# A change to a kernel

A Trainium2 kernel in raw Bass. Each change is traced through the code before it is run; then its result is given, and at the end why.

## The inputs

From the reference program:

~~~python
kernel_name = 'mk_macaron_d2_jaxref_r8_67fc8e'
~~~

The reference program's inputs, by name, type and shape:

~~~text
L0_attn_x: float32 [4, 1024, 128]
L0_attn_W_k: float32 [128, 128]
L0_attn_W_v: float32 [128, 128]
L0_attn_W_o: float32 [128, 128]
L0_ffn_w1: float32 [128, 512]
L0_ffn_b1: float32 [512]
L0_ffn_w2: float32 [512, 128]
L0_ffn_b2: float32 [128]
L1_attn_ln_gamma: float32 [128]
L1_attn_ln_beta: float32 [128]
L1_attn_w_qkv: float32 [3072, 128]
L1_attn_w_out: float32 [128, 1024]
L1_attn_b_out: float32 [128]
L1_ffn_wqkv: float32 [2, 128, 1536]
L1_ffn_q_scale: float32 [2, 64]
L1_ffn_k_scale: float32 [2, 64]
L1_ffn_wo: float32 [2, 512, 128]
L1_ffn_ln_g: float32 [2, 128]
L1_ffn_ln_b: float32 [2, 128]
L1_ffn_w1: float32 [2, 128, 682]
L1_ffn_b1: float32 [2, 682]
L1_ffn_w2: float32 [2, 341, 128]
L1_ffn_b2: float32 [2, 128]
~~~

## The kernel

This version passes the check below. Parts that the changes do not touch are left out, as marked.

~~~python
from contextlib import ExitStack
import concourse.bass as bass
from concourse import mybir
import numpy as np
F32 = mybir.dt.float32
F32R = mybir.dt.float32r
BF16 = mybir.dt.bfloat16
ALU = mybir.AluOpType
ACT = mybir.ActivationFunctionType
AX = mybir.AxisListType
P = 128
B, S = 4, 1024
TPB = S // P
NT = B * TPB
EPS = 1e-5
BIG = -1e30
class Ctx:
    pass
def semaphores(nc, stack, first=100):
    made = []
    def sem(name):
        made.append(stack.enter_context(nc.semaphore(name, num=first + len(made))))
        return made[-1]
# ... lines 24 to 28 left out
        sem, clear = semaphores(nc, st, first=200)
# ... lines 30 to 63 left out
def gelu_ffn(nc, c, w1_d, b1_d, w2_d, b2_d):
# ... lines 65 to 69 left out
    with ExitStack() as st:
        def sb(name, shape, dt=F32):
            return st.enter_context(nc.sbuf_tensor(c.fresh(name), shape, dt))
# ... lines 73 to 81 left out
        sem, clear = semaphores(nc, st)
# ... lines 83 to 100 left out
        with nc.Block() as block:
            @block.gpsimd
            def _(pool):
# ... lines 104 to 106 left out
                bias = half_b2[:].rearrange("p (g e) -> p g e", g=1).broadcast_to([P, G, P])
# ... lines 108 to 111 left out
            def _(dve):
# ... lines 113 to 118 left out
                def sums(i):
                    dve.wait_ge(down_ready, i + 1)
                    dve.wait_ge(x_b2_ready, i + 1)
                    dve.scalar_tensor_tensor(c.X[:, bass.ds(i * G, G), :].rearrange("p g e -> p (g e)"), down[:, 0, :], 0.5,
                                             x_b2[:].rearrange("p g e -> p (g e)"),
                                             ALU.mult, ALU.add).then_inc(x_ready, 1)
                dve.sem_inc(x_ready, 1)
# ... lines 126 to 136 left out
            def _(pe):
                pe.wait_ge(weights, 64)
                def turn(i):
                    pe.wait_ge(xn_ready, i * G + G)
                    for j in range(G):
                        m = pe.transpose(tr[:, 0, j * P:(j + 1) * P], xn[:, j, :], c.ident[:])
                    m.then_inc(tr_ready, 1)
# ... lines 144 to 165 left out
            def _(act):
                act.wait_ge(weights, 64)
                act.sem_inc(hid_ready, CH)
                act.preload_act_table(ACT.Gelu)
                with act.Fori(0, STEPS) as i:
                    for k in range(CH):
                        up = (up0, up1)[k // 2]
                        act.wait_ge(up_ready, i * CH + k + 1)
# ... lines 174 to 230 stand in the diff
                    sp.dma_start(wk[:], wk_d).then_inc(loaded, 16)
# ... lines 232 to 251 stand in the diff
                        for t in range(TPB):
                            m = pe.matmul(c.slots[0][:, t // 4, (t % 4) * P:(t % 4 + 1) * P],
# ... lines 254 to 260 stand in the diff
                        m.then_inc(qT_ready, 1)
# ... lines 262 to 275 stand in the diff
                    dve.wait_ge(loaded, 80)
                    dve.scalar_tensor_tensor(merged[:], c.slots[2][:, 0, 0:P], SCALE, block_mask[:], ALU.mult, ALU.mult)\
# ... lines 278 to 447 stand in the diff
            turned = sem("turned")
            cT_ready = sem("cT_ready")
            y_ready = sem("y_ready")
            x_ready = sem("x_ready")
            cT = [oT[:, 512 * k:512 * k + 512] for k in range(2)]
            G = 4
            with nc.Block() as block:
# ... lines 455 to 472 left out
                def _(act):
                    for i in range(NT // G):
# ... lines 475 to 477 left out
                        act.activation(cT[i % 2], c.slots[i % 2][:, 0, :], ACT.Copy).then_inc(cT_ready, 1)
                @block.vector
                def _(dve):
                    for i in range(NT // G):
                        xs = c.X[:, i * G:(i + 1) * G, :].rearrange("p t d -> p (t d)")
                        dve.wait_ge(y_ready, i + 1)
                        dve.tensor_tensor(xs, c.slots[2 + i % 2][:, 0, :], xs, ALU.add).then_inc(x_ready, 1)
            clear()
def local_layers(nc, c, d):
    HEADS, D, WIN = 8, 64, 64
    PAIRS = HEADS // 2
    LONE = 4
# ... lines 490 to 494 left out
    JOBS = ["next t1", "tq0", "tq1", "tq2", "tq3", "s0", "s1", "s2", "s3", "next qk0", "pt0", "pt1", "pt2", "pt3",
            "o0", "o1", "o2", "o3", "t2", "next v0", "next qk1", "hc", "next v1", "next qk2", "t3", "next v2",
            "next qk3", "up0", "next v3", "up1", "up2", "down"]
    flat = "p a n -> p (a n)"
# ... lines 499 to 501 left out
        return c.slots[JOBS.index(job if job in JOBS else "next " + job) % 4]
    with ExitStack() as st:
        def sb(name, shape, dt=F32):
            return st.enter_context(nc.sbuf_tensor(c.fresh(name), shape, dt))
# ... lines 506 to 515 left out
        centre = sb("centre", [P, P])
# ... lines 517 to 520 left out
        sq = [sb(f"sq{k}", [P, 1024]) for k in range(2)]
# ... lines 522 to 550 left out
        with ExitStack() as st2:
            sem, clear = semaphores(nc, st2)
            h_ready = sem("h_ready")
            loaded = sem("loaded")
# ... lines 555 to 576 left out
        sem, clear = semaphores(nc, st)
        w_qk_loaded = sem("w_qk_loaded")
        w_loaded = sem("w_loaded")
# ... lines 580 to 587 left out
        sq_ready = sem("sq_ready")
# ... lines 589 to 591 left out
        v_ready = sem("v_ready")
        v_out = sem("v_out")
        v_carried = sem("v_carried")
        norm_ready = sem("norm_ready")
# ... lines 596 to 601 left out
        s_ready = sem("s_ready")
# ... lines 603 to 610 left out
        o_ready = sem("o_ready")
# ... lines 612 to 695 left out
                    def values(u, j):
                        if u is FIRST and j >= 2:
                            pe.wait_ge(turn_ready, 3 * (j - 2) + 3)
                        pe.matmul(slot(f"v{j}")[:, 0, :], hT[:, j * P:(j + 1) * P], w_v[:], start=True, stop=True)\
                            .then_inc(v_ready, 1)
# ... lines 701 to 833 left out
                    def values(u, j):
                        if j == 0:
                            act.activation(v_mix[64:P, 0, :], v_mix[64:P, G, :], ACT.Copy).then_inc(v_carried, 1)
                        act.wait_ge(v_ready, G * u + j + 1)
                        own = slot(f"v{j}")[:, 0, :]
                        act.activation(v_mix[0:64, j, :], own[0:64, :], ACT.Copy).then_inc(v_out, 1)
                        if j == G - 1:
                            act.wait_ge(v_carried, u + 1)
                        act.activation(v_mix[64:P, j + 1, :], own[64:P, :], ACT.Copy).then_inc(v_out, 1)
                        act.activation(v[:, j, :], own, ACT.Copy).then_inc(v_out, 1)
                    def norms(u):
                        act.wait_ge(norm2_ready, G * u + G + 2)
                        act.activation(norm[:], norm2[:], ACT.Sqrt).then_inc(norm_ready, 1)
# ... lines 847 to 1049 left out
def normalised_columns(nc, c, dst, gain=None, shift=None, twice=False, loaded=None):
# ... lines 1051 to 1055 left out
        sem, clear = semaphores(nc, st)
# ... lines 1057 to 1089 left out
def causal_attention(nc, c, gain_d, shift_d, w_d, wo_d, bias_d):
    HEADS, D = 16, 64
    PAIRS = HEADS // 2
    UNITS = B * PAIRS
    JOBS = 2 * TPB
    WIDE = JOBS // 2
    USES = JOBS - WIDE // 2
    RING = 8
    T_LAG, PV_LAG = 3, 7
    AHEAD = PV_LAG + 1
    PROJECT = {8: (0,), 9: (1,), 10: (2,), 11: (3,), 12: (4,), 13: (5,)}
    PARTS = (0, 2, 4, 8, 12)
    HALF = S // 2
    flat = "p a n -> p (a n)"
# ... lines 1104 to 1106 left out
        unit, n = n // JOBS, n % JOBS
        return unit * USES + (n if n < WIDE else WIDE + (n - WIDE) // 2)
    with ExitStack() as st:
        def sb(name, shape, dt=F32):
            return st.enter_context(nc.sbuf_tensor(c.fresh(name), shape, dt))
        gain = sb("gain", [P, 1])
        shift = sb("shift", [P, 1])
        bias = sb("bias", [P, P])
        xT = sb("xT", [P, NT * P])
        w = sb("w_qkv", [P, 3, P])
        wo = sb("w_out", [P, P])
# ... lines 1118 to 1126 left out
        inv = sb("inv", [P, JOBS])
        oT = sb("oT", [P, S])
        turn = c.slots[2]
# ... lines 1130 to 1132 left out
            loaded = sem("loaded")
# ... lines 1134 to 1141 left out
        sem, clear = semaphores(nc, st)
        w_loaded = sem("w_loaded")
        wo_loaded = sem("wo_loaded")
        x_ready = sem("x_ready")
        p_ready = sem("p_ready")
        hi_ready = sem("hi_ready")
        lo_ready = sem("lo_ready")
        xv_ready = sem("xv_ready")
        v_ready = sem("v_ready")
        s_ready = sem("s_ready")
        max_ready = sem("max_ready")
        e_ready = sem("e_ready")
        inv_ready = sem("inv_ready")
# ... lines 1155 to 1158 left out
        o_ready = sem("o_ready")
        oT_ready = sem("oT_ready")
# ... lines 1161 to 1164 left out
        with nc.Block() as block:
# ... lines 1166 to 1174 left out
            def _(pe):
# ... lines 1176 to 1192 left out
                def scores(u, n, k, first=False):
                    i, h = tile_of(n), n % 2
                    if n % JOBS < 2:
                        unit = u + n // JOBS
                        pe.wait_ge(lo_ready, PARTS[4] * (unit + 1))
                        pe.wait_ge(v_ready, 2 * unit + h + 1)
                    if not (first and n < 2):
                        pe.wait_ge(e_ready, JOBS * u + n - 1)
                    qi = q[k][h][:, i * P:(i + 1) * P]
                    for bank in range(i // 4 + 1):
                        lo, hi = bank * 512, min((i + 1) * P, bank * 512 + 512)
                        out = c.slots[h][:, bank, 0:hi - lo]
                        pe.matmul(out, qi, k_hi[k][h][:, lo:hi], start=True, stop=False)
                        if bank == i // 4:
                            pe.matmul(c.slots[h][:, bank, hi - lo - P:hi - lo], c.ident_bf[:], c.causal[:],
                                      start=False, stop=False, skip_group_check=True)
                        m = pe.matmul(out, qi, k_lo[k][h][:, lo:hi], start=False, stop=True)
                    m.then_inc(s_ready, 1)
                def transpose(u, n, first=False):
                    r = n % RING
                    pe.wait_ge((scaled_dve, scaled_act)[n % 2], TPB * u + n // 2 + 1)
                    for bank, at, tiles in pieces(n):
                        if not (first and bank_uses(n) == 0):
                            pe.wait_ge(eT_out[bank], USES * u + bank_uses(n))
                        for t in range(tiles):
                            m = pe.transpose(turn[:, bank, t * P:(t + 1) * P], e[r][:, (at + t) * P:(at + t + 1) * P], c.ident[:])
                        m.then_inc(turned[bank], 1)
                def values(u, n, k):
                    i = tile_of(n)
                    if n == 1:
                        pe.wait_ge(x_ready, u + 1)
                    for bank in range(2):
                        pe.wait_ge(eT_out[bank], USES * u + bank_uses(n) + 1)
                    for t in range(i + 1):
                        for h in range(2):
                            m = pe.matmul(o[64 * h:64 * h + 64, i // 4, (i % 4) * P:(i % 4 + 1) * P],
                                          v[k][:, t, 64 * h:64 * h + 64], eT[(n - 1 + h) % RING][:, t * P:(t + 1) * P],
                                          start=(t == 0), stop=(t == i), skip_group_check=True)
                    if i == 0:
                        m.then_inc(o_ready, 1)
# ... lines 1233 to 1259 left out
            def _(dve):
                def low_part(u, m, k):
                    cols = slice(m % 2 * HALF, (m % 2 + 1) * HALF)
                    dve.wait_ge(hi_ready, PARTS[4] * u + PARTS[m + 1])
                    for h in range(2):
                        rows, others = slice(64 * h, 64 * h + 64), slice(64 - 64 * h, P - 64 * h)
# ... lines 1266 to 1273 left out
                def tick(u, n, k):
# ... lines 1275 to 1280 left out
                    last = n - 1
# ... lines 1282 to 1284 left out
                    if last >= 0:
# ... lines 1286 to 1288 left out
                        if last % 2 == 0:
                            dve.wait_ge(inv_ready, JOBS * u + last + 1)
                            part = e[last % RING][:, 0:(tile_of(last) + 1) * P]
# ... lines 1292 to 1315 left out
            def _(act):
                def project_out(u, m, k):
                    cols = slice(m % 2 * HALF, (m % 2 + 1) * HALF)
                    act.wait_ge(p_ready, 6 * u + m + 1)
                    if m >= 4:
                        act.activation(v[k][:, 4 * (m - 4):4 * (m - 3), :].rearrange("p t d -> p (t d)"), c.slots[m % 2][:, 1, :],
                                       ACT.Copy).then_inc(v_ready, 1)
                        return
                    for h in range(2):
                        rows, others = slice(64 * h, 64 * h + 64), slice(64 - 64 * h, P - 64 * h)
                        slot = c.slots[m % 2][rows, 1, :]
                        if m < 2:
                            act.activation(q[k][h][rows, cols], slot, ACT.Copy, scale=D ** -0.5).then_inc(hi_ready, 1)
                        else:
                            for out in (rows, others):
                                act.activation(k_hi[k][h][out, cols], slot, ACT.Copy).then_inc(hi_ready, 1)
                def tick(u, n, k):
                    i, h, col = tile_of(n), n % 2, n % JOBS
                    last = n - 1
# ... lines 1335 to 1339 left out
                    act.activation(e[n % RING][:, 0:(i + 1) * P], c.slots[h][:].rearrange(flat)[:, 0:(i + 1) * P], ACT.Exp,
                                   bias=nmax[:, col:col + 1], accum_out=total[:, col:col + 1]).then_inc(e_ready, 1)
                    if last > 0 and last % 2 == 1:
                        col = last % JOBS
                        act.wait_ge(inv_ready, JOBS * u + last + 1)
                        part = e[last % RING][:, 0:(tile_of(last) + 1) * P]
                        act.activation(part, part, ACT.Copy, scale=inv[:, col:col + 1]).then_inc(scaled_act, 1)
                def evacuate(u, n):
                    for bank, at, tiles in pieces(n):
                        if bank == 1:
                            act.wait_ge(turned[1], USES * u + bank_uses(n) + 1)
                            act.activation(eT[n % RING][:, at * P:(at + tiles) * P], turn[:, 1, 0:tiles * P],
                                           ACT.Copy).then_inc(eT_out[1], 1)
# ... lines 1353 to 1362 left out
            def _(pool):
                wide = bias[:].rearrange("p (t d) -> p t d", t=1).broadcast_to([P, NT, P])
                pool.tensor_tensor(c.X[:], c.X[:], wide, ALU.add).then_inc(x_ready, 1)
                with pool.Fori(0, UNITS) as u:
                    pool.wait_ge(p_ready, 6 * u + 6)
                    pool.tensor_copy(xv[:], xT[:, bass.ds((((u + 1) % UNITS) // PAIRS) * S, S)]).then_inc(xv_ready, 1)
        clear()
# ... lines 1370 to 1384 stand in the diff
    t = np.arange(S, dtype=np.float32)
    freqs = (t[:, None] * inv_freq[None, :]).astype(np.float64)
    growth = ((half + 0.4 * D) / (1.4 * D)).astype(np.float64)[None, :] ** ((t - S // 2) / (WIN // 2)).astype(np.float64)[:, None]
    both = [np.stack([8 * f * growth, f / growth], axis=1) for f in (np.cos(freqs), np.sin(freqs))]
    angles = np.stack([np.concatenate([both[0], both[0]], axis=2), np.concatenate([-both[1], both[1]], axis=2)], axis=1)
    angles = angles.astype(np.float32).reshape(TPB, P, 2, 2, D).transpose(1, 0, 2, 3, 4)
    r, k = np.arange(P)[:, None] % WIN, np.arange(2 * WIN)[None, :]
    second = np.arange(P)[:, None] >= WIN
    place = np.where(second, k, (k + WIN) % (2 * WIN))
    inside = (place >= r) & (place <= r + WIN)
    first = inside & (second | (place >= WIN))
# ... lines 1396 to 1405 stand in the diff
        sem, clear = semaphores(nc, st)
        loaded = sem("loaded")
        constants_ready = sem("constants_ready")
        with nc.Block() as block:
            @block.sync
            def _(sp):
                sp.dma_start(c.X[:], x_d.rearrange("(t p) d -> p t d", p=P)).then_inc(loaded, 16)
                sp.dma_start(c.ident[:], c.const["ident"]).then_inc(loaded, 16)
                sp.dma_start(future[:], c.const["causal"]).then_inc(loaded, 16)
            @block.vector
            def _(dve):
                dve.memset(c.eps[:], EPS).then_inc(constants_ready, 1)
                dve.wait_ge(loaded, 48)
                dve.tensor_copy(c.ident_bf[:], c.ident[:]).then_inc(constants_ready, 1)
                dve.tensor_copy(c.causal[:], future[:]).then_inc(constants_ready, 1)
        clear()
def store_x(nc, c, out_d):
    with ExitStack() as st:
        sem, clear = semaphores(nc, st)
        stored = sem("stored")
        with nc.Block() as block:
            @block.sync
            def _(sp):
                sp.dma_start(out_d.rearrange("(t p) d -> p t d", p=P), c.X[:]).then_inc(stored, 16)
                sp.wait_ge(stored, 16)
def open_ctx(nc, st, const):
    c = Ctx()
    c.const = const
    c.count = [0]
    c.X = st.enter_context(nc.sbuf_tensor("X", [P, NT, P], F32))
    c.ident = st.enter_context(nc.sbuf_tensor("ident", [P, P], F32))
    c.ident_bf = st.enter_context(nc.sbuf_tensor("ident_bf", [P, P], BF16))
    c.causal = st.enter_context(nc.sbuf_tensor("causal", [P, P], BF16))
# ... lines 1439 to 1441 left out
    c.second = st.enter_context(nc.sbuf_tensor("second", [P, NT], F32))
    c.rstd = st.enter_context(nc.sbuf_tensor("rstd", [P, NT], F32))
    c.eps = st.enter_context(nc.sbuf_tensor("eps", [P, 1], F32))
    c.slots = [st.enter_context(nc.psum_tensor(f"slot{k}", [P, 2, 512], F32)) for k in range(4)]
    def fresh(name):
        c.count[0] += 1
        return f"{name}_{c.count[0]}"
    c.fresh = fresh
# ... lines 1450 to 1460 stand in the diff
    half[:, :, 0, :hid], half[:, :, 1, :hid] = w1[:, :, :hid], w1[:, :, hid:]
    bias = np.zeros((n, 2, chunks * P), b1.dtype)
    bias[:, 0, :hid], bias[:, 1, :hid] = b1[:, :hid], b1[:, hid:]
    down = np.zeros((n, chunks * P, P), w2.dtype)
    down[:, :hid] = w2
    small = np.concatenate([ln_g[:, None], ln_b[:, None], bias.reshape(n, 2 * chunks, P)], axis=1).transpose(0, 2, 1)
    qk = np.stack([q_scale, k_scale], axis=1)
    scales = np.stack([qk, np.concatenate([qk[:, :, 32:], qk[:, :, :32]], axis=2)], axis=1)
    return {
# ... lines 1470 to 1474 left out
        "small": np.ascontiguousarray(small),
        "b2": np.ascontiguousarray(np.broadcast_to(b2[:, None, :], (n, P, P))),
        "scales": np.ascontiguousarray(np.broadcast_to(scales[:, None], (n, P, 2, 2, 64))),
    }
def macaron(nc, d, out_d):
    with ExitStack() as st:
        c = open_ctx(nc, st, {k[6:]: d[k] for k in d if k.startswith("const_")})
# ... lines 1482 to 1488 stand in the diff
        local_layers(nc, c, local)
        store_x(nc, c, out_d)
def kernel(**inputs):
    import concourse.bacc as bacc
    from concourse.bass_utils import run_bass_kernel_spmd
    a = {k: np.asarray(v) for k, v in inputs.items()}
    flipped = lambda m: np.ascontiguousarray(m.T)
    rows = lambda r: np.ascontiguousarray(np.broadcast_to(r, (P, r.shape[0])))
    causal_w, causal_wo = causal_layout(a["L1_attn_w_qkv"], a["L1_attn_w_out"])
    names = ["wqkv", "q_scale", "k_scale", "wo", "ln_g", "ln_b", "w1", "b1", "w2", "b2"]
    data = {
        "x": a["L0_attn_x"].reshape(NT * P, P),
# ... lines 1501 to 1507 stand in the diff
    data.update({"local_" + k: v for k, v in local_layout(*[a["L1_ffn_" + n] for n in names]).items()})
    data.update({"const_" + k: v for k, v in host_constants().items()})
    nc = bacc.Bacc("TRN2", target_bir_lowering=False, num_devices=1)
    arrays = {f"in_{k}_dram": np.ascontiguousarray(v) for k, v in data.items()}
    d = {k: nc.dram_tensor(f"in_{k}_dram", v.shape, mybir.dt.from_np(v.dtype), kind="ExternalInput").ap()
# ... lines 1513 to 1517 left out
~~~

## The check

Each version is built for the chip and then run in the instruction-level simulator with its race detector on. The run must end, and the outputs must be finite and agree with the reference within bounds. A version can fail by a data race, a semaphore race, a deadlock, NaN or inf, wrong values, a read of memory that it has not written, or a refusal by the build. The simulator fills memory that was never written with NaN and refuses most reads of bytes that still belong to an earlier tile. The race detector takes semaphore waits and drains, with what follows from them, as order. Queue order serves between TensorE's matmuls and transposes, except in the row-tile case below; on another engine it does not order a compute instruction's write after an earlier compute instruction's read, whatever the distance. It also counts as data races, when nothing orders them, two engines on one PSUM bank and 32-partition quadrant, reads included; two matmuls from different row tiles of one tiling mode into one bank and quadrant; and two Pool instructions in which different Q7 cores both read or both write the same 16 partitions, the cores being counted from each operand's start partition. A wait on an engine's compute instruction covers its earlier compute instructions. Most reads of SBUF or PSUM bytes last written under another tensor's name are refused, padding included.

## Change 1, to the kernel above

~~~diff
--- before.py
+++ after.py
@@ -174,57 +174,61 @@
                         act.activation(hid[:, k, :], up[:, k % 2, :], ACT.Gelu,
                                        bias=b1[:, k:k + 1]).then_inc(hid_ready, 1)
         clear()
-def distance_attention(nc, c, wk_d, wv_d, wo_d, rep_d, sel_d, masks_d):
+def distance_attention(nc, c, wk_d, wv_d, wo_d, sel_d):
     HEADS, D = 16, 8
     SCALE = float(np.float32(1) / np.sqrt(np.float32(D)))
     GROUP = 4
-    UNITS = B * HEADS // GROUP
-    JOBS = TPB * GROUP
-    AHEAD = 6
-    VALUES = {GROUP * t + 5 + 2 * half + (t + half == 0): (t, half) for t in range(TPB) for half in range(2)}
-    SIDES = {8: (0, 0), 12: (0, 1), 20: (1, 0), 24: (1, 1)}
+    GROUPS = HEADS // GROUP
+    JOBS = 2 * TPB * 2
+    RING = 3
+    E_RING = 8
+    V_LAG = 4
+    TURN = 4
+    ROWS = 36
+    flat = "p a n -> p (a n)"
+    def place(n):
+        return n // (2 * TPB), n // 2 % TPB, n % 2
     with ExitStack() as st:
         def sb(name, shape, dt=F32):
             return st.enter_context(nc.sbuf_tensor(c.fresh(name), shape, dt))
         wk = sb("wk", [P, P])
         wo_eff = sb("w_eff", [P, P])
-        xT = sb("xT", [P, NT * P])
-        sqT = sb("sqT", [P, NT * P])
         q_all = sb("q_all", [P, NT, HEADS, D])
-        bias_all = sb("bias_all", [P, NT, HEADS])
-        rep = [sb(f"rep{k}", [P, 2, P]) for k in range(2)]
-        sel = [sb(f"sel{k}", [P, 2, P]) for k in range(2)]
-        masks = sb("masks", [P, 8])
-        key_parts = sb("key_parts", [P, S], F32R)
+        q_hi = sb("q_hi", [P, NT * P], F32R)
+        q_lo = sb("q_lo", [P, NT * P], F32R)
+        n_hl = sb("n_hl", [P, NT * P], F32R)
         query = [[sb(f"query{k}{p}", [P, S], F32R) for p in range(2)] for k in range(2)]
-        keys = [[sb(f"keys{k}{j}", [P, S], F32R) for j in range(GROUP)] for k in range(2)]
+        keys = [[sb(f"keys{k}{p}", [P, S], F32R) for p in range(2)] for k in range(2)]
         v = [sb(f"v{k}", [P, TPB, GROUP, 32]) for k in range(2)]
-        bias = [sb(f"bias{k}", [P, TPB, GROUP]) for k in range(2)]
-        e = [sb(f"e{r}", [P, S]) for r in range(2 * GROUP)]
         oT = sb("oT", [P, S])
-        inv = sb("inv", [P, TPB, GROUP])
+        inv = sb("inv", [P, 2, 4, GROUP])
         ctx_all = sb("ctx_all", [P, NT, P])
-        flat = "p a n -> p (a n)"
         with ExitStack() as st2:
             sem, clear = semaphores(nc, st2, first=150)
             loaded = sem("loaded")
             q_ready = sem("q_ready")
             q_out = sem("q_out")
             qT_ready = sem("qT_ready")
-            sqT_ready = sem("sqT_ready")
+            hi_ready = sem("hi_ready")
+            lo_ready = sem("lo_ready")
             sq_ready = sem("sq_ready")
             norm_ready = sem("norm_ready")
-            bias_ready = sem("bias_ready")
+            norm_hi_ready = sem("norm_hi_ready")
+            norm_lo_ready = sem("norm_lo_ready")
             cross_ready = sem("cross_ready")
             merged_ready = sem("merged_ready")
             eff_ready = sem("eff_ready")
             eff_out = sem("eff_out")
-            v_clear = sem("v_clear")
-            wv = st2.enter_context(nc.sbuf_tensor(c.fresh("wv"), [P, P], F32))
-            wo = st2.enter_context(nc.sbuf_tensor(c.fresh("wo"), [P, P], F32))
-            block_mask = st2.enter_context(nc.sbuf_tensor(c.fresh("block_mask"), [P, P], F32))
-            merged = st2.enter_context(nc.sbuf_tensor(c.fresh("merged"), [P, P], F32))
-            sq = e[0]
+            cleared = sem("cleared")
+            def sb2(name, shape, dt=F32):
+                return st2.enter_context(nc.sbuf_tensor(c.fresh(name), shape, dt))
+            xT = sb2("xT", [P, NT * P])
+            wv = sb2("wv", [P, P])
+            wo = sb2("wo", [P, P])
+            block_mask = sb2("block_mask", [P, P])
+            sel = sb2("sel", [P, HEADS])
+            merged = sb2("merged", [P, P])
+            sq = [sb2(f"sq{k}", [P, S]) for k in range(2)]
             with nc.Block() as block:
                 @block.sync
                 def _(sp):
@@ -232,20 +236,32 @@
                     sp.dma_start(wv[:], wv_d).then_inc(loaded, 16)
                     sp.dma_start(wo[:], wo_d).then_inc(loaded, 16)
                     sp.dma_start(block_mask[:], c.const["block_mask"]).then_inc(loaded, 16)
-                    sp.dma_start(masks[:], masks_d).then_inc(loaded, 16)
+                    sp.dma_start(sel[:], sel_d).then_inc(loaded, 16)
             normalised_columns(nc, c, xT)
             with nc.Block() as block:
                 @block.gpsimd
                 def _(pool):
                     for k in range(2):
-                        pool.memset(v[k][:], 0.0).then_inc(v_clear, 1)
-                    pool.wait_ge(v_clear, 2)
+                        pool.memset(v[k][:], 0.0).then_inc(cleared, 1)
+                        for p in range(2):
+                            pool.memset(query[k][p][:].bitcast(F32), 1.0).then_inc(cleared, 1)
+                            pool.memset(keys[k][p][:].bitcast(F32), 1.0).then_inc(cleared, 1)
+                    pool.wait_ge(cleared, 10)
                     for k in range(2):
-                        pool.memset(v[k][:, :, :, D:D + 1], 1.0).then_inc(v_clear, 1)
+                        pool.memset(v[k][:, :, :, D:D + 1], 1.0).then_inc(cleared, 1)
                 @block.tensor
                 def _(pe):
                     pe.wait_ge(loaded, 80)
                     pe.matmul(c.slots[2][:, 0, 0:P], wv[:], wk[:], start=True, stop=True).then_inc(cross_ready, 1)
+                    def norms(b):
+                        pe.wait_ge(sq_ready, b + 1)
+                        if b:
+                            pe.wait_ge(norm_hi_ready, b)
+                            pe.wait_ge(norm_lo_ready, b)
+                        for half in range(2):
+                            m = pe.matmul(c.slots[2][0:HEADS, half, :], sel[:], sq[b % 2][:, half * 512:half * 512 + 512],
+                                          start=True, stop=True)
+                        m.then_inc(norm_ready, 1)
                     for b in range(B):
                         if b:
                             pe.wait_ge(q_out, b)
@@ -254,7 +270,8 @@
                                           xT[:, (b * TPB + t) * P:(b * TPB + t + 1) * P], wk[:], start=True, stop=True)
                         m.then_inc(q_ready, 1)
                         if b:
-                            pe.wait_ge(sqT_ready, b)
+                            pe.wait_ge(sq_ready, b)
+                            pe.wait_ge(lo_ready, b)
                         for half in range(2):
                             m = pe.matmul(c.slots[1][:, half, :], wk[:], xT[:, b * S + half * 512:b * S + half * 512 + 512],
                                           start=True, stop=True)
@@ -262,14 +279,27 @@
                         if b == 0:
                             pe.wait_ge(merged_ready, 1)
                             pe.matmul(c.slots[3][:, 0, 0:P], merged[:], wo[:], start=True, stop=True).then_inc(eff_ready, 1)
+                        if b:
+                            norms(b - 1)
+                    norms(B - 1)
                 @block.scalar
                 def _(act):
+                    def norm_out(b):
+                        act.wait_ge(norm_ready, b + 1)
+                        act.activation(n_hl[0:HEADS, b * S:(b + 1) * S], c.slots[2][0:HEADS].rearrange(flat),
+                                       ACT.Copy).then_inc(norm_hi_ready, 1)
                     for b in range(B):
                         act.wait_ge(q_ready, b + 1)
                         act.activation(q_all[:, b * TPB:(b + 1) * TPB, :, :].rearrange("p t h d -> p (t h d)"),
                                        c.slots[0][:].rearrange(flat), ACT.Copy).then_inc(q_out, 1)
                         act.wait_ge(qT_ready, b + 1)
-                        act.activation(sqT[:, b * S:(b + 1) * S], c.slots[1][:].rearrange(flat), ACT.Square).then_inc(sqT_ready, 1)
+                        act.activation(q_hi[:, b * S:(b + 1) * S], c.slots[1][:].rearrange(flat), ACT.Copy).then_inc(hi_ready, 1)
+                        if b >= 2:
+                            act.wait_ge(norm_ready, b - 1)
+                        act.activation(sq[b % 2][:], c.slots[1][:].rearrange(flat), ACT.Square).then_inc(sq_ready, 1)
+                        if b:
+                            norm_out(b - 1)
+                    norm_out(B - 1)
                 @block.vector
                 def _(dve):
                     dve.wait_ge(cross_ready, 1)
@@ -278,170 +308,154 @@
                        .then_inc(merged_ready, 1)
                     dve.wait_ge(eff_ready, 1)
                     dve.tensor_copy(wo_eff[:], c.slots[3][:, 0, 0:P]).then_inc(eff_out, 1)
+                    def norm_low(b):
+                        cols = slice(b * S, (b + 1) * S)
+                        dve.wait_ge(norm_hi_ready, b + 1)
+                        dve.tensor_tensor(n_hl[32:32 + HEADS, cols], c.slots[2][0:HEADS].rearrange(flat),
+                                          n_hl[0:HEADS, cols].bitcast(F32), ALU.subtract).then_inc(norm_lo_ready, 1)
                     for b in range(B):
-                        tiles = slice(b * TPB, (b + 1) * TPB)
-                        rows = q_all[:, tiles, :, :].rearrange("p t h d -> p (t h d)")
-                        dve.wait_ge(q_out, b + 1)
+                        cols = slice(b * S, (b + 1) * S)
+                        dve.wait_ge(hi_ready, b + 1)
+                        dve.wait_ge(sq_ready, b + 1)
+                        dve.tensor_tensor(q_lo[:, cols], c.slots[1][:].rearrange(flat), q_hi[:, cols].bitcast(F32),
+                                          ALU.subtract).then_inc(lo_ready, 1)
                         if b:
-                            dve.wait_ge(norm_ready, b)
-                        dve.tensor_tensor(sq[:], rows, rows, ALU.mult).then_inc(sq_ready, 1)
-                        dve.wait_ge(sq_ready, b + 1)
-                        dve.tensor_reduce(bias_all[:, tiles, :].rearrange("p t h -> p (t h)"),
-                                          sq[:].rearrange("p (g d) -> p g d", d=D), AX.X, ALU.add).then_inc(norm_ready, 1)
-                    dve.wait_ge(norm_ready, B)
-                    dve.tensor_scalar(bias_all[:], bias_all[:], -SCALE, None, ALU.mult).then_inc(bias_ready, 1)
+                            norm_low(b - 1)
+                    norm_low(B - 1)
             clear()
         with ExitStack() as st2:
             sem, clear = semaphores(nc, st2)
-            w_loaded = sem("w_loaded")
-            p_ready = sem("p_ready")
-            step_dve = sem("step_dve")
-            p_out = sem("p_out")
-            sides_ready = sem("sides_ready")
+            stacked = sem("stacked")
             v_ready = sem("v_ready")
             s_ready = sem("s_ready")
             e_ready = sem("e_ready")
             o_ready = sem("o_ready")
-            o_out = sem("o_out")
+            oT_out = sem("oT_out")
             oT_ready = sem("oT_ready")
             inv_ready = sem("inv_ready")
             ctx_ready = sem("ctx_ready")
+            DMAS = 10 * GROUP
+            e = [st2.enter_context(nc.sbuf_tensor(c.fresh(f"e{r}"), [P, S], F32)) for r in range(E_RING)]
+            def over_units(engine, unit, rest=None):
+                for g in range(GROUPS):
+                    unit(0, g, first=(g == 0))
+                with engine.Fori(1, B - 1) as b:
+                    for g in range(GROUPS):
+                        unit(b, g)
+                for g in range(GROUPS):
+                    unit(B - 1, g, last=(g == GROUPS - 1))
             with nc.Block() as block:
                 @block.sync
                 def _(sp):
-                    def load(u, k):
-                        sp.dma_start(rep[k][:], rep_d[bass.ds(u % 4, 1)].rearrange("a p c m -> (a p) c m")).then_inc(w_loaded, 16)
-                        sp.dma_start(sel[k][:], sel_d[bass.ds(u % 4, 1)].rearrange("a p c m -> (a p) c m")).then_inc(w_loaded, 16)
-                    load(0, 0)
-                    with sp.Fori(0, UNITS // 2) as i:
-                        for k in range(2):
-                            sp.wait_ge(p_ready, 4 * i + 2 * k + 2)
-                            load(2 * i + k + 1, 1 - k)
+                    def stack(b, g, first=False, last=False):
+                        k, cols = g % 2, bass.ds(b * S, S)
+                        if not first and not (isinstance(b, int) and b == 0 and g == 1):
+                            sp.wait_ge(s_ready, JOBS * (GROUPS * b + g - 1))
+                        for j in range(GROUP):
+                            to, head = 64 * (j % 2), GROUP * g + j
+                            q_to, k_to = query[k][j // 2], keys[k][j // 2]
+                            hi, lo = (part[D * head:D * head + D, cols].bitcast(F32) for part in (q_hi, q_lo))
+                            for part, (for_q, for_k) in enumerate(((hi, hi), (lo, hi), (hi, lo), (lo, lo))):
+                                at = to + part * D
+                                sp.dma_start(q_to[at:at + D, :].bitcast(F32), for_q).then_inc(stacked, 16)
+                                sp.dma_start(k_to[at:at + D, :].bitcast(F32), for_k).then_inc(stacked, 16)
+                            norms = n_hl[head:head + 33:32, cols].bitcast(F32)
+                            sp.dma_start(q_to[to + 32:to + 34, :].bitcast(F32), norms).then_inc(stacked, 16)
+                            sp.dma_start(k_to[to + 34:to + 36, :].bitcast(F32), norms).then_inc(stacked, 16)
+                    over_units(sp, stack)
                 @block.gpsimd
                 def _(pool):
-                    def rows(u, k):
-                        tiles = bass.ds((u // 4 % B) * TPB, TPB)
-                        pool.tensor_copy(v[k][:, :, :, 0:D], q_all[:, tiles, bass.ds(u % 4 * GROUP, GROUP), :]).then_inc(v_ready, 1)
-                        pool.tensor_copy(bias[k][:], bias_all[:, tiles, bass.ds(u % 4 * GROUP, GROUP)]).then_inc(v_ready, 1)
-                    rows(0, 0)
-                    with pool.Fori(0, UNITS // 2) as i:
-                        for k in range(2):
-                            pool.wait_ge(o_ready, 2 * i + k + 1)
-                            rows(2 * i + k + 1, 1 - k)
+                    def rows(b, g, first=False, last=False):
+                        k, tiles = g % 2, bass.ds(b * TPB, TPB)
+                        if not first and not (isinstance(b, int) and b == 0 and g == 1):
+                            pool.wait_ge(o_ready, 2 * (GROUPS * b + g - 1))
+                        pool.tensor_copy(v[k][:, :, :, 0:D], q_all[:, tiles, GROUP * g:GROUP * g + GROUP, :]).then_inc(v_ready, 1)
+                    over_units(pool, rows)
                 @block.tensor
                 def _(pe):
-                    def sides(u, k, p, half):
-                        if p == 0 and half == 0:
-                            pe.wait_ge(w_loaded, 32 * u + 32)
-                        pe.wait_ge(p_out, 2 * u + p + 1)
-                        cols = (u // 4 % B) * S
-                        pe.matmul(c.slots[2][:, half, :], rep[k][:, p, :], xT[:, bass.ds(cols + half * 512, 512)],
-                                  start=True, stop=False)
-                        m = pe.matmul(c.slots[2][:, half, :], sel[k][:, p, :], sqT[:, bass.ds(cols + half * 512, 512)],
-                                      start=False, stop=True)
-                        if half == 1:
-                            m.then_inc(p_ready, 1)
-                    def scores(u, k, n):
-                        t, j = n % JOBS // GROUP, n % GROUP
-                        if n % JOBS in (0, 2):
-                            pe.wait_ge(sides_ready, 2 * (u + n // JOBS) + n % JOBS // 2 + 2)
+                    def scores(b, g, n, first):
+                        u, k = GROUPS * b + g, g % 2
+                        half, t, p = place(n)
+                        if n == 0:
+                            pe.wait_ge(stacked, 16 * DMAS * (u + 1))
+                        if not (first and n < RING):
+                            pe.wait_ge(e_ready, JOBS * u + n - (1 if n < 2 else 2))
+                        out = c.slots[n % RING]
+                        for h in range(2):
+                            rows = slice(64 * h, 64 * h + ROWS)
+                            m = pe.matmul(out[:, h, :], keys[k][p][rows, t * P:(t + 1) * P],
+                                          query[k][p][rows, half * 512:half * 512 + 512], start=True, stop=True)
+                        m.then_inc(s_ready, 1)
+                    def values(b, g, n):
+                        u, k = GROUPS * b + g, g % 2
+                        half, t, _ = place(n)
                         pe.wait_ge(e_ready, JOBS * u + n + 1)
-                        for half in range(2):
-                            m = pe.matmul(c.slots[n % 2][:, half, :], keys[k][j][:, t * P:(t + 1) * P],
-                                          query[k][j // 2][:, half * 512:half * 512 + 512], start=True, stop=True)
-                        m.then_inc(s_ready, 1)
-                    def values(u, k, t, half):
-                        pe.wait_ge(e_ready, JOBS * u + 2 + GROUP * t + GROUP)
-                        if t == 0 and half == 0:
-                            pe.wait_ge(v_ready, 2 * u + 2)
-                            pe.wait_ge(ctx_ready, u + 1)
+                        if t == 0:
+                            if half == 0:
+                                pe.wait_ge(v_ready, u + 1)
+                            if not (isinstance(u, int) and u == 0):
+                                pe.wait_ge(ctx_ready, 2 * u + half - 1)
                         for j in range(GROUP):
                             m = pe.matmul(c.slots[3][32 * j:32 * j + 32, half, :], v[k][:, t, j, :],
-                                          e[GROUP * (t % 2) + j][:, half * 512:half * 512 + 512],
+                                          e[(n - 1 + j // 2) % E_RING][:, j % 2 * 512:j % 2 * 512 + 512],
                                           start=(t == 0), stop=(t == TPB - 1), skip_group_check=True)
-                        if t == TPB - 1 and half == 1:
+                        if t == TPB - 1:
                             m.then_inc(o_ready, 1)
-                    def turn(u):
-                        pe.wait_ge(o_out, u + 1)
-                        for t in range(TPB):
-                            m = pe.transpose(c.slots[3][:, t // 4, (t % 4) * P:(t % 4 + 1) * P], oT[:, t * P:(t + 1) * P], c.ident[:])
+                    def turn(b, g, half):
+                        u = GROUPS * b + g
+                        pe.wait_ge(oT_out, 2 * u + half + 1)
+                        for t in range(4):
+                            m = pe.transpose(c.slots[3][:, half, t * P:(t + 1) * P], oT[:, half * 512 + t * P:half * 512 + (t + 1) * P],
+                                             c.ident[:])
                         m.then_inc(oT_ready, 1)
-                    pe.sem_inc(o_ready, 1)
-                    for p in range(2):
-                        for half in range(2):
-                            sides(0, 0, p, half)
-                    for n in range(AHEAD):
-                        scores(0, 0, n)
-                    with pe.Fori(0, UNITS // 2) as i:
-                        for k in range(2):
-                            u = 2 * i + k
-                            for n in range(AHEAD, JOBS + AHEAD):
-                                scores(u, k if n < JOBS else 1 - k, n)
-                                if n in VALUES:
-                                    values(u, k, *VALUES[n])
-                                if n in SIDES:
-                                    sides(u + 1, 1 - k, *SIDES[n])
-                            turn(u)
+                    def after(b, g, n, first):
+                        def back(m):
+                            if m >= 0:
+                                return b, g, m
+                            if first:
+                                return None
+                            return (b, g - 1, m + JOBS) if g else (b - 1, GROUPS - 1, m + JOBS)
+                        done = back(n - V_LAG)
+                        if done and done[2] % 2 == 1:
+                            values(*done)
+                        done = back(n - V_LAG - TURN)
+                        if done and done[2] % (2 * TPB) == 2 * TPB - 1:
+                            turn(done[0], done[1], done[2] // (2 * TPB))
+                    def unit(b, g, first=False, last=False):
+                        for n in range(JOBS):
+                            scores(b, g, n, first)
+                            after(b, g, n, first)
+                        if last:
+                            for n in range(JOBS, JOBS + V_LAG + TURN):
+                                if (n - V_LAG) < JOBS and (n - V_LAG) % 2 == 1:
+                                    values(b, g, n - V_LAG)
+                            turn(b, g, 1)
+                    over_units(pe, unit)
                 @block.scalar
                 def _(act):
-                    act.sem_inc(e_ready, 2)
                     act.preload_act_table(ACT.Exp)
-                    def exp(u, k, n):
-                        t, j = n % JOBS // GROUP, n % GROUP
-                        if n % JOBS == 0:
-                            act.wait_ge(v_ready, 2 * (u + n // JOBS) + 2)
-                        act.wait_ge(s_ready, JOBS * u + n + 1)
-                        act.activation(e[n % (2 * GROUP)][:], c.slots[n % 2][:].rearrange(flat), ACT.Exp,
-                                       bias=bias[k][:, t, j:j + 1]).then_inc(e_ready, 1)
-                    for n in range(AHEAD):
-                        exp(0, 0, n)
-                    with act.Fori(0, UNITS // 2) as i:
-                        for k in range(2):
-                            for n in range(AHEAD, JOBS + AHEAD):
-                                exp(2 * i + k, k if n < JOBS else 1 - k, n)
+                    def unit(b, g, first=False, last=False):
+                        u = GROUPS * b + g
+                        for n in range(JOBS):
+                            act.wait_ge(s_ready, JOBS * u + n + 1)
+                            act.activation(e[n % E_RING][:], c.slots[n % RING][:].rearrange(flat), ACT.Exp,
+                                           scale=2 * SCALE).then_inc(e_ready, 1)
+                    over_units(act, unit)
                 @block.vector
                 def _(dve):
-                    OWN = 5
-                    def sides(u, k, p):
-                        slot = c.slots[2][:].rearrange(flat)
-                        quarter = query[k][p]
-                        own = OWN * (2 * u + p)
-                        dve.wait_ge(p_ready, 2 * u + p + 1)
-                        dve.wait_ge(sides_ready, 2 * u + p + 1)
-                        dve.tensor_scalar(key_parts[:], slot, 2 * SCALE, None, ALU.mult).then_inc(step_dve, 1)
-                        dve.tensor_scalar(quarter[:], slot, masks[:, 6:7], None, ALU.mult).then_inc(step_dve, 1)
-                        dve.wait_ge(step_dve, own + 1)
-                        dve.scalar_tensor_tensor(key_parts[64:P, :], slot[64:P, :], 2 * SCALE, key_parts[64:P, :].bitcast(F32),
-                                                 ALU.mult, ALU.subtract).then_inc(step_dve, 1)
-                        dve.wait_ge(step_dve, own + 2)
-                        for r in (32, 96):
-                            dve.scalar_tensor_tensor(quarter[r:r + 32, :], slot[r:r + 32, :], masks[r:r + 32, 6:7],
-                                                     quarter[r:r + 32, :].bitcast(F32), ALU.mult, ALU.subtract)\
-                               .then_inc(step_dve if r == 32 else p_out, 1)
-                        dve.wait_ge(step_dve, own + 3)
-                        for j in range(2):
-                            m = dve.tensor_scalar(keys[k][2 * p + j][:], key_parts[:].bitcast(F32), masks[:, 2 * j:2 * j + 1],
-                                                  masks[:, 2 * j + 1:2 * j + 2], ALU.mult, ALU.add)
-                            m.then_inc(step_dve if j == 0 else sides_ready, 1)
-                    dve.sem_inc(p_out, 1)
-                    dve.sem_inc(ctx_ready, 1)
-                    dve.sem_inc(sides_ready, 1)
-                    sides(0, 0, 0)
-                    sides(0, 0, 1)
-                    with dve.Fori(0, UNITS // 2) as i:
-                        for k in range(2):
-                            u = 2 * i + k
-                            sides(u + 1, 1 - k, 0)
-                            sides(u + 1, 1 - k, 1)
-                            dve.wait_ge(o_ready, u + 2)
-                            dve.tensor_copy(oT[:], c.slots[3][:].rearrange(flat)).then_inc(o_out, 1)
-                            dve.wait_ge(oT_ready, u + 1)
-                            rows = c.slots[3][:].rearrange("p a (t j d) -> p (a t) j d", j=GROUP, d=32)
-                            dve.reciprocal(inv[:], rows[:, :, :, D]).then_inc(inv_ready, 1)
-                            dve.wait_ge(inv_ready, u + 1)
-                            dst = ctx_all[:, bass.ds((u // 4) * TPB, TPB), bass.ds(u % 4 * 32, 32)]
+                    def unit(b, g, first=False, last=False):
+                        u = GROUPS * b + g
+                        for half in range(2):
+                            dve.wait_ge(o_ready, 2 * u + half + 1)
+                            dve.tensor_copy(oT[:, half * 512:half * 512 + 512], c.slots[3][:, half, :]).then_inc(oT_out, 1)
+                            dve.wait_ge(oT_ready, 2 * u + half + 1)
+                            rows = c.slots[3][:, half, :].rearrange("p (t j d) -> p t j d", j=GROUP, d=32)
+                            dve.reciprocal(inv[:, half], rows[:, :, :, D]).then_inc(inv_ready, 1)
+                            dve.wait_ge(inv_ready, 2 * u + half + 1)
+                            dst = ctx_all[:, bass.ds(b * TPB + 4 * half, 4), 32 * g:32 * g + 32]
                             dve.tensor_tensor(dst.rearrange("p t (j d) -> p t j d", d=D), rows[:, :, :, 0:D],
-                                              inv[:].unsqueeze(3).broadcast_to([P, TPB, GROUP, D]), ALU.mult).then_inc(ctx_ready, 1)
+                                              inv[:, half].unsqueeze(3).broadcast_to([P, 4, GROUP, D]), ALU.mult).then_inc(ctx_ready, 1)
+                    over_units(dve, unit)
             clear()
         with ExitStack() as st2:
             sem, clear = semaphores(nc, st2)
@@ -1370,15 +1384,7 @@
 def host_constants():
     eye = np.eye(P, dtype=np.float32)
     future = np.triu(np.full((P, P), BIG, np.float32), 1)
-    sel = np.zeros((4, P, 2, 4, 32), np.float32)
-    for head in range(16):
-        sel[head // 4, head * 8:head * 8 + 8, head // 2 % 2, :, 16 + head % 2] = 1
-    masks = np.zeros((4, 32, 8), np.float32)
-    for j in range(2):
-        masks[:, 8 * j:8 * j + 8, 2 * j] = 1
-        masks[0:2, 16 + j, 2 * j + 1] = -1
-    masks[:, :, 6] = 1
-    masks[:, 16:18, 6] = np.float32(1) / np.sqrt(np.float32(8))
+    sel = np.kron(np.eye(16, dtype=np.float32), np.full((8, 1), -0.5, np.float32))
     D, WIN = 64, 64
     half = np.arange(0, D, 2, dtype=np.float32)
     inv_freq = np.float32(1) / np.float32(10000) ** (half / np.float32(D))
@@ -1396,10 +1402,15 @@
     band = np.stack([np.tile(np.where(m, np.float32(0), np.float32(BIG)), (1, 4)) for m in (first, inside)], axis=1)
     flags = np.tile(np.array([[0, 1]], np.float32), (P, 1))
     centre = eye - np.float32(1) / np.float32(P)
+    half_eye = np.concatenate([np.eye(64, dtype=np.float32)] * 2)
+    none, every = np.zeros((P, 64), np.float32), np.full((P, 64), BIG, np.float32)
+    corner_tri = np.concatenate([np.triu(np.full((64, 64), BIG, np.float32), 1)] * 2)
+    corner = np.stack([np.stack([np.concatenate([half_eye, none], 1), np.concatenate([none, half_eye], 1)], axis=1),
+                       np.stack([np.concatenate([corner_tri, every], 1), np.concatenate([none, corner_tri], 1)], axis=1)], axis=1)
     block_mask = np.kron(np.eye(16, dtype=np.float32), np.ones((8, 8), np.float32))
-    return {"ident": eye, "sel": sel.reshape(4, P, 2, P), "masks": masks.reshape(P, 8), "block_mask": block_mask,
+    return {"ident": eye, "sel": sel, "block_mask": block_mask,
             "angles": np.ascontiguousarray(angles), "band": band.astype(np.float32), "flags": flags,
-            "centre": centre, "causal": future}
+            "centre": centre, "causal": future, "corner": np.ascontiguousarray(corner)}
 def load_x(nc, c, x_d):
     with ExitStack() as st:
         future = st.enter_context(nc.sbuf_tensor(c.fresh("future"), [P, P], F32))
@@ -1450,11 +1461,6 @@
     return c
 def causal_layout(w_qkv, w_out):
     return np.ascontiguousarray(w_qkv.reshape(3, 8, P, P).transpose(1, 3, 0, 2)), np.ascontiguousarray(w_out.T.reshape(8, P, P))
-def distance_layout(W_k):
-    wT = W_k.T.reshape(P, 4, 2, 16)
-    rep = np.zeros((4, P, 2, 4, 32), W_k.dtype)
-    rep[:, :, :, :, 0:16] = wT.transpose(1, 0, 2, 3)[:, :, :, None, :]
-    return rep.reshape(4, P, 2, P)
 def local_layout(wqkv, q_scale, k_scale, wo, ln_g, ln_b, w1, b1, w2, b2):
     n, hid, chunks = wqkv.shape[0], w2.shape[1], 3
     half = np.zeros((n, P, 2, chunks * P), w1.dtype)
@@ -1482,7 +1488,7 @@
         local = {k[6:]: d[k] for k in d if k.startswith("local_")}
         load_x(nc, c, d["x"])
         gelu_ffn(nc, c, d["ffn_w1"], d["ffn_b1"], d["ffn_w2"], d["ffn_b2"])
-        distance_attention(nc, c, d["dist_wk"], d["dist_wv"], d["dist_wo"], d["dist_rep"], c.const["sel"], c.const["masks"])
+        distance_attention(nc, c, d["dist_wk"], d["dist_wv"], d["dist_wo"], c.const["sel"])
         gelu_ffn(nc, c, d["ffn_w1"], d["ffn_b1"], d["ffn_w2"], d["ffn_b2"])
         local_layers(nc, c, local)
         causal_attention(nc, c, d["causal_gain"], d["causal_shift"], d["causal_w"], d["causal_wo"], d["causal_bias"])
@@ -1501,7 +1507,7 @@
         "ffn_w1": a["L0_ffn_w1"], "ffn_b1": flipped(a["L0_ffn_b1"].reshape(-1, P)),
         "ffn_w2": a["L0_ffn_w2"], "ffn_b2": rows(a["L0_ffn_b2"]),
         "dist_wk": flipped(a["L0_attn_W_k"]), "dist_wv": flipped(a["L0_attn_W_v"]),
-        "dist_wo": flipped(a["L0_attn_W_o"]), "dist_rep": distance_layout(a["L0_attn_W_k"]),
+        "dist_wo": flipped(a["L0_attn_W_o"]),
         "causal_gain": a["L1_attn_ln_gamma"].reshape(P, 1), "causal_shift": a["L1_attn_ln_beta"].reshape(P, 1),
         "causal_w": causal_w, "causal_wo": causal_wo, "causal_bias": rows(a["L1_attn_b_out"]),
     }
~~~

### Trace

1. The hunks in order.
 - Hunk 1 renames parameters, drops `xT`, `sqT`, bias, masks and `rep`, and adds `q_hi`, `q_lo`, `n_hl` (F32R), `query`/`keys` pairs, and in an inner stack `xT`, `sel`, `sq` x2.
 - Hunks 2 to 5 (set-up): `sel` load; 12 Pool memsets on `cleared`; `norms` on PE into `c.slots[2]`; hi/lo/norm splits on ACT and DVE.
 - Hunk 6 (main block): SP stacks operands by DMA on `stacked`; Pool fills `v`; PE scores in slots 0 to 2, values and turns in slot 3; ACT exp into `e` ring of 8; DVE normalises.
 - The remaining hunks: constants (`sel`, unused `corner`), layout and call arguments.

2. Arithmetic. Does the new formula still give the distance score? `sel` holds -0.5 per head, so `norms` gives -0.5|q|². Query rows 32:34 hold norm hi/lo and rows 34:36 stay 1.0; keys have 1.0 in 32:34 and norms in 34:36. The parts (hi,hi), (lo,hi), (hi,lo), (lo,lo) fill rows 0:32. The product is q·k − |q|²/2 − |k|²/2, and `scale=2 * SCALE` yields −SCALE·|q−k|². `n_hl[head:head + 33:32]` names partitions head and head+32, where the hi and lo halves were written. The values agree.

3. Set-up waits.
 - `c.slots[1]`: ACT reads twice (`hi_ready`, `sq_ready`), DVE reads after both, PE rewrites after `sq_ready` b and `lo_ready` b. No two engines share the bank.
 - `c.slots[2]`: the cross product is read by DVE before `merged_ready`, on which PE waits before `norms(0)`. Then `norms(b)` waits for `norm_hi_ready` and `norm_lo_ready` b.
 - `sq[b % 2]`: at b=2 ACT waits `norm_ready` 1, given by `norms(0)`, which PE issues in trip 1 with `sq_ready` 1 already met. No cycle. Only the first 10 memsets are waited for inside (`cleared` 10), and 2+8=10 matches.
 - `norm_low` has one PSUM and one SBUF input, both from partition 0, writing from partition 32; that is a start on a quadrant.

4. Score ring. `c.slots[n % RING]` with JOBS=32: does 32 % 3 = 2 break the wrap? At n=0 of unit u, slot 0 was last used by job 30, whose exp brings `e_ready` to 32u−1; the wait is 32u+0−1. At n=1, slot 1 was job 31: count 32u, wait 32u. At n=2 the wait is 32u, more than job 29 needs. At n=17 the wait is 32u+15, exactly after exp 14. The ring holds.

5. Row tiles. `rows = slice(64 * h, 64 * h + ROWS)` puts h=0 and h=1 in different row tiles, and `out[:, h, :]` puts them in different banks. A later use of a bank comes from the same row tile and after the exp. No bank is shared by two row tiles.

6. `e` ring. Exp n overwrites job n−8, read by `values(n-8)` or `values(n-7)`. Exp n waits for scores n; before it PE has issued values up to n−5, and the Trainium skill's PSUM page says matmuls complete in program order. Closed, and 32 % 8 = 0 keeps the wrap aligned.

7. Slot 3. `values` half 0 of unit u waits `ctx_ready` 2u−1 (unit u−1, half 0), half 1 waits 2u. `turn` of half 0 follows at n=23, after job 15's values at n=19; the old unit's half 1 turns at n=7 in bank 1 while new values start in bank 0 at n=5. The four column groups sit in separate quadrants, so their `start` flags do not clear each other. `inv[:, half]` is rewritten only after the chain `ctx_ready`, values, `o_ready`. The last unit issues values 29 and 31, then `turn(b, g, 1)`. DVE counts match.

8. Pool `rows`: unit u waits `o_ready` 2(u−1), so unit u−2 is done with `v[k]`. Counts of `v_ready`: one per unit, PE waits u+1; units 0 and 1 write different buffers, and Pool's own in-order increments are one engine's. Closed.

9. Operand stacking. Per unit 4 heads × (8+2) = 40 DMAs, `DMAS` = 40, 640 increments. PE waits `stacked, 16 * DMAS * (u + 1)`: 640 for unit 0, 1280 for unit 1. Is unit 1 held back until unit 0 has landed? The SP guard is `if not first and not (isinstance(b, int) and b == 0 and g == 1)`, so units 0 and 1 both skip the wait. SP issues 80 DMAs straight on, all adding to `stacked`. Nothing between them waits on `stacked`.

10. Does queue order rescue that? The skill's DMA page says completion is not FIFO per issuing engine, and that when two DMAs in flight share a semaphore, the later one's early increments can fill the count while the earlier still lacks data. It also says the sequencer writes 16 − k at once when fewer engines take part: an 8-partition copy pre-posts 8, a 2-partition norm copy 14. So 640 can be reached by, say, 39 finished DMAs of unit 0, a partial one, and increments of unit 1. PE may then read `query[0]` or `keys[0]` before a row has landed.

11. Middle trip. Unit 2 waits `s_ready` 32·(2−1) = 32, which says only that unit 0's scores ran. Unit 1's 40 DMAs may still be in flight as unit 2's begin on the same semaphore, and PE's wait for 1280 is ambiguous again. The same holds for each u up to 14; only unit 15 has no successor. Before the removed `load`, SP waited `p_ready` 2u+2, which came after PE's `w_loaded` wait for unit u, so one unit alone was in flight there. That protection went with the removed block.

12. Overwriting. The rewrite of `query[k]` by unit u+2 waits for unit u's scores, so the read side is ordered; the fault lies in the completion count alone.

13. Space and build. The main stack loses 32 KiB of `xT`/`sqT` and 16 KiB of keys and gains 48 KiB of splits; `rep`, `sel`, masks, bias and `key_parts` leave, so it does not grow. The DMAs are F32 on both sides by `bitcast`, so no cast is asked of SP.

14. Weighing. The ring, bank and value counts close. The `stacked` wait is met by increments of two units' DMAs from the first score on, on the very first unit, and no line separates them. The forecast is a semaphore race at PE's wait on `stacked`; the data race on `query`/`keys` is its consequence.

Verdict before the run: it fails with a semaphore race (chance of passing: 17 in 100).

### Result

The version failed with a semaphore race.

~~~text
SemaphoreRace: PE (I-1810) waits for semaphore $100 stacked >= 640, which can be met by SP (I-1005) (incremented it to 16), SP (I-1006) (incremented it to 32), SP (I-1007) (incremented it to 48), SP (I-1008) (incremented it to 64), SP (I-1009) (incremented it to 80), SP (I-1010) (incremented it to 96), SP (I-1011) (incremented it to 112), SP (I-1012) (incremented it to 128), SP (I-1013) (incremented it to 144), SP (I-1014) (incremented it to 160), SP (I-1015) (incremented it to 176), SP (I-1016) (incremented it to 192), SP (I-1017) (incremented it to 208), SP (I-1018) (incremented it to 224), SP (I-1019) (incremented it to 240), SP (I-1020) (incremented it to 256), SP (I-1021) (incremented it to 272), SP (I-1022) (incremented it to 288), SP (I-1023) (incremented it to 304), SP (I-1024) (incremented it to 320), SP (I-1025) (incremented it to 336), SP (I-1026) (incremented it to 352), SP (
~~~

## Trying a fix

Steps 9 to 11 found this fault: `PE (I-1810)` at `stacked >= 640` is unit 0's wait, and the listed `SP (I-1005)` onward are DMAs adding 16 each; the message is cut before its end. Each operand buffer needs its own completion count, so that both units may stay in flight.

~~~diff
--- before.py
+++ after.py
@@ -326,5 +326,5 @@
         with ExitStack() as st2:
             sem, clear = semaphores(nc, st2)
-            stacked = sem("stacked")
+            stacked = [sem(f"stacked{k}") for k in range(2)]
             v_ready = sem("v_ready")
             s_ready = sem("s_ready")
@@ -358,9 +358,9 @@
                             for part, (for_q, for_k) in enumerate(((hi, hi), (lo, hi), (hi, lo), (lo, lo))):
                                 at = to + part * D
-                                sp.dma_start(q_to[at:at + D, :].bitcast(F32), for_q).then_inc(stacked, 16)
-                                sp.dma_start(k_to[at:at + D, :].bitcast(F32), for_k).then_inc(stacked, 16)
+                                sp.dma_start(q_to[at:at + D, :].bitcast(F32), for_q).then_inc(stacked[k], 16)
+                                sp.dma_start(k_to[at:at + D, :].bitcast(F32), for_k).then_inc(stacked[k], 16)
                             norms = n_hl[head:head + 33:32, cols].bitcast(F32)
-                            sp.dma_start(q_to[to + 32:to + 34, :].bitcast(F32), norms).then_inc(stacked, 16)
-                            sp.dma_start(k_to[to + 34:to + 36, :].bitcast(F32), norms).then_inc(stacked, 16)
+                            sp.dma_start(q_to[to + 32:to + 34, :].bitcast(F32), norms).then_inc(stacked[k], 16)
+                            sp.dma_start(k_to[to + 34:to + 36, :].bitcast(F32), norms).then_inc(stacked[k], 16)
                     over_units(sp, stack)
                 @block.gpsimd
@@ -378,5 +378,5 @@
                         half, t, p = place(n)
                         if n == 0:
-                            pe.wait_ge(stacked, 16 * DMAS * (u + 1))
+                            pe.wait_ge(stacked[k], 16 * DMAS * (GROUPS // 2 * b + g // 2 + 1))
                         if not (first and n < RING):
                             pe.wait_ge(e_ready, JOBS * u + n - (1 if n < 2 else 2))
~~~

Unit u+2 adds to `stacked[k]` only after SP's `s_ready` wait, hence after PE's wait for unit u on that semaphore. Even and odd units count 640 per use, eight uses each; `GROUPS // 2 * b + g // 2` is the use number across loop trips. One more semaphore takes no tensor space. The remaining risk is a fault in values, slot 3 or numerics that the early stop hid; the recounted waits close, so a pass is likely. Chance of passing: 86 in 100.

The patched version passed the check.

The pass confirms that a completion count per buffer ends the ambiguous wait, and shows in the simulator that no second fault was hidden; the patched version was not run on a chip. It cures the fault and gives up only one semaphore: two units' DMAs may still be in flight. Making SP wait for unit u's full `stacked` count before stacking unit u+1 is another place, at the cost of that overlap.

## Why change 1 failed

The Trainium skill's DMA page decides the case: DMAs do not complete first in, first out, so while two units' DMAs are in flight on one semaphore, a wait for the first unit's total can be met by the second unit's increments. Before the change, SP's `p_ready` wait before `load` followed PE's `w_loaded` wait, so one unit was in flight. The hazard is real on a chip: the page reports stale data on trn2 from this pattern in one test program; this kernel was not run on one.

The trace in hindsight. The forecast was right. Steps 9 and 10 decided it and hold; step 11 correctly extends the fault to the later units, up to u = 14. Step 1 is wrong on three small points that do not affect the verdict: the main block stands in hunk 5, not hunk 6, which changes the constants; the signature drops `rep_d` and `masks_d` rather than renaming parameters; and hunk 1 does not add the `query`/`keys` pairs, since `query` is unchanged and `keys` goes from four tensors per buffer to two. The patched version leaves the score ring, `e` ring, slot 3, `inv` and `v_ready` lines of steps 4 to 8 untouched, so its pass answers those doubts in the simulator. Stale reads of `query` and `keys` were named as a consequence, not a second fault. No deciding step rested on left-out lines or a guess.

To carry over. When the wait that holds back a prefetch is moved or dropped, check whether two units' DMAs can be in flight on one semaphore; if so, a cumulative wait for the first unit's total can be met by the second unit's increments.
